# Clean-up of the vector engine's edge-pass helpers, together with an edge table and a semaphore from setup

A Trainium2 kernel in raw Bass, reviewed for correctness before it was run.

## The reference

~~~python
import numpy as np
import jax
import jax.numpy as jnp
def _softmax(x, axis=-1):
    return jax.nn.softmax(x, axis=axis)
def _gelu(x):
    return jax.nn.gelu(x, approximate=True)
def _silu(x):
    return jax.nn.silu(x)
def _sigmoid(x):
    return jax.nn.sigmoid(x)
def _layernorm(x, axis=-1, eps=1e-05):
    m = jnp.mean(x, axis=axis, keepdims=True)
    v = jnp.var(x, axis=axis, keepdims=True)
    return (x - m) / jnp.sqrt(v + eps)
def _scatter_add(tgt, idx, src, axis=0):
    return tgt.at[idx].add(src)
def _segment_sum(src, seg, n):
    return jax.ops.segment_sum(src, seg, n)
kernel_name = 'mk_gnn_preln_d4_gnn_r16_e114c2'
def setup_inputs(seed: int=0):
    np.random.seed(seed)
    _w = jnp.asarray
    def _rec_inputs():
        import jax
        import jax.numpy as jnp
        _gk = jax.random.key(seed)
        x = -0.000202 + 1 * jax.random.normal(jax.random.fold_in(_gk, 1), (6250, 128), jnp.float32)
        src = jax.random.randint(jax.random.fold_in(_gk, 2), (100000,), 0, 6250, jnp.int32)
        dst = jax.random.randint(jax.random.fold_in(_gk, 3), (100000,), 0, 6250, jnp.int32)
        _o = jnp.argsort(dst, stable=True)
        src = src[_o]
        dst = dst[_o]
        edge_attr_128 = jax.random.uniform(jax.random.fold_in(_gk, 13), (100000, 128), jnp.float32, 0.0, 1)
        edge_attr_3 = 0.000669165 + 0.999965 * jax.random.normal(jax.random.fold_in(_gk, 14), (100000, 3), jnp.float32)
        edge_weight = jax.random.uniform(jax.random.fold_in(_gk, 16), (100000,), jnp.float32, 0.0, 4.99999)
        return (x, src, dst, edge_attr_128, edge_attr_3, edge_weight)
    x, src, dst, edge_attr_128, edge_attr_3, edge_weight = _rec_inputs()
    def _L0_gnn_setup():
        import jax, jax.numpy as jnp
        import numpy as np
        N_NODES = 3125
        IN_DIM = 128
        OUT_DIM = 128
        N_EDGES = 50000
        key = jax.random.key(seed)
        k_x, k_e, k_ws, k_wn = jax.random.split(key, 4)
        x = jax.random.normal(k_x, (N_NODES, IN_DIM), dtype=jnp.float32)
        edge_index = jax.random.randint(k_e, (2, N_EDGES), 0, N_NODES, dtype=jnp.int64)
        lim = 1.0 / np.sqrt(IN_DIM)
        W_self = jax.random.uniform(k_ws, (OUT_DIM, IN_DIM), jnp.float32, -lim, lim)
        W_neigh = jax.random.uniform(k_wn, (OUT_DIM, IN_DIM), jnp.float32, -lim, lim)
        bias = jnp.zeros((OUT_DIM,), jnp.float32)
        return {'x': x, 'edge_index': edge_index, 'W_self': W_self, 'W_neigh': W_neigh, 'bias': bias}
    _L0_gnn_all = _L0_gnn_setup()
    _L0_gnn_in = {k: v for k, v in _L0_gnn_all.items() if k in ('W_self', 'W_neigh', 'bias')}
    del _L0_gnn_all
    def _L1_gnn_setup():
        import jax, jax.numpy as jnp
        import numpy as np
        IN_FEATS = 128
        OUT_FEATS = 128
        N_NODES = 1250
        N_EDGES = 40000
        R_MIN, R_MAX = (0.0, 5.0)
        LN2 = 0.6931471805599453
        def ssp(x):
            return jax.nn.softplus(x) - LN2
        key = jax.random.key(seed)
        ks = jax.random.split(key, 12)
        h = jax.random.normal(ks[0], (N_NODES, IN_FEATS), dtype=jnp.float32)
        edge_feat = jax.random.uniform(ks[1], (N_EDGES, IN_FEATS), dtype=jnp.float32)
        dist = jax.random.uniform(ks[2], (N_EDGES,), dtype=jnp.float32) * R_MAX
        src = jax.random.randint(ks[3], (N_EDGES,), 0, N_NODES)
        dst = jax.random.randint(ks[4], (N_EDGES,), 0, N_NODES)
        s = 0.1
        W1 = jax.random.normal(ks[5], (IN_FEATS, IN_FEATS), dtype=jnp.float32) * s
        b1 = jnp.zeros((IN_FEATS,), dtype=jnp.float32)
        W2 = jax.random.normal(ks[6], (IN_FEATS, IN_FEATS), dtype=jnp.float32) * s
        b2 = jnp.zeros((IN_FEATS,), dtype=jnp.float32)
        W3 = jax.random.normal(ks[7], (IN_FEATS, OUT_FEATS), dtype=jnp.float32) * s
        b3 = jnp.zeros((OUT_FEATS,), dtype=jnp.float32)
        return {'h': h, 'edge_feat': edge_feat, 'dist': dist, 'src': src, 'dst': dst, 'W1': W1, 'b1': b1, 'W2': W2, 'b2': b2, 'W3': W3, 'b3': b3}
    _L1_gnn_all = _L1_gnn_setup()
    _L1_gnn_in = {k: v for k, v in _L1_gnn_all.items() if k in ('W1', 'b1', 'W2', 'b2', 'W3', 'b3')}
    del _L1_gnn_all
    def _L2_gnn_setup():
        import jax, jax.numpy as jnp
        import numpy as np
        N_NODES = 6250
        N_EDGES = 100000
        D = 128
        N_LAYERS = 3
        def _sage_layer(x, src, dst, Wl, Wr, bias, n_nodes):
            msg_sum = jax.ops.segment_sum(x[src], dst, num_segments=n_nodes)
            cnt = jax.ops.segment_sum(jnp.ones((src.shape[0], 1), x.dtype), dst, num_segments=n_nodes)
            mean = msg_sum / jnp.maximum(cnt, 1.0)
            return mean @ Wl + x @ Wr + bias
        key = jax.random.key(seed)
        k1, k2, k3, k4, k5 = jax.random.split(key, 5)
        scale = 1.0 / np.sqrt(D)
        x = jax.random.normal(k1, (N_NODES, D), dtype=jnp.float32)
        edge_index = jax.random.randint(k2, (2, N_EDGES), 0, N_NODES, dtype=jnp.int64)
        W_agg = jax.random.normal(k3, (N_LAYERS, D, D), dtype=jnp.float32) * scale
        W_root = jax.random.normal(k4, (N_LAYERS, D, D), dtype=jnp.float32) * scale
        b = jax.random.normal(k5, (N_LAYERS, D), dtype=jnp.float32) * scale
        return {'x': x, 'edge_index': edge_index, 'W_agg': W_agg, 'W_root': W_root, 'b': b}
    _L2_gnn_all = _L2_gnn_setup()
    _L2_gnn_in = {k: v for k, v in _L2_gnn_all.items() if k in ('W_agg', 'W_root', 'b')}
    del _L2_gnn_all
    def _L3_gnn_setup():
        import jax, jax.numpy as jnp
        import numpy as np
        N, E, IN, H, ED = (3125, 50000, 128, 128, 3)
        EPS = 1e-05
        def _gat_conv(x, src, dst, ea, W, a_src, a_dst, We, a_edge, bias):
            n = x.shape[0]
            loops = jnp.arange(n, dtype=src.dtype)
            s = jnp.concatenate([src, loops])
            d = jnp.concatenate([dst, loops])
            ea_full = jnp.concatenate([ea, jnp.broadcast_to(ea.mean(0), (n, ea.shape[1]))], 0)
            h = x @ W
            al_s = h @ a_src
            al_d = h @ a_dst
            al_e = ea_full @ We @ a_edge
            alpha = jax.nn.leaky_relu(al_s[s] + al_d[d] + al_e, 0.2)
            amax = jax.ops.segment_max(alpha, d, num_segments=n)
            ex = jnp.exp(alpha - amax[d])
            denom = jax.ops.segment_sum(ex, d, num_segments=n)
            coef = ex / (denom[d] + 1e-16)
            out = jax.ops.segment_sum(h[s] * coef[:, None], d, num_segments=n)
            return out + bias
        def _bn(x, gamma, beta):
            mu = x.mean(0)
            var = ((x - mu) ** 2).mean(0)
            return (x - mu) * jax.lax.rsqrt(var + EPS) * gamma + beta
        key = jax.random.key(seed)
        ks = jax.random.split(key, 40)
        inp = {'x': jax.random.normal(ks[0], (N, IN), jnp.float32), 'edge_index': jax.random.randint(ks[1], (2, E), 0, N, dtype=jnp.int32), 'batch': jnp.zeros((N,), jnp.int32), 'edge_attr': jax.random.normal(ks[2], (E, ED), jnp.float32)}
        i = 3
        for l, cin in ((1, IN), (2, H), (3, H)):
            s = 1.0 / np.sqrt(cin)
            inp[f'W{l}'] = jax.random.normal(ks[i], (cin, H), jnp.float32) * s
            i += 1
            inp[f'as{l}'] = jax.random.normal(ks[i], (H,), jnp.float32) * 0.1
            i += 1
            inp[f'ad{l}'] = jax.random.normal(ks[i], (H,), jnp.float32) * 0.1
            i += 1
            inp[f'We{l}'] = jax.random.normal(ks[i], (ED, H), jnp.float32) * 0.5
            i += 1
            inp[f'ae{l}'] = jax.random.normal(ks[i], (H,), jnp.float32) * 0.1
            i += 1
            inp[f'b{l}'] = jnp.zeros((H,), jnp.float32)
            inp[f'g{l}'] = jnp.ones((H,), jnp.float32)
            inp[f'be{l}'] = jnp.zeros((H,), jnp.float32)
        return inp
    _L3_gnn_all = _L3_gnn_setup()
    _L3_gnn_in = {k: v for k, v in _L3_gnn_all.items() if k in ('W1', 'as1', 'ad1', 'We1', 'ae1', 'b1', 'g1', 'be1', 'W2', 'as2', 'ad2', 'We2', 'ae2', 'b2', 'g2', 'be2', 'W3', 'as3', 'ad3', 'We3', 'ae3', 'b3', 'g3', 'be3')}
    del _L3_gnn_all
    return {'x': x, 'src': src, 'dst': dst, 'edge_attr_128': edge_attr_128, 'edge_attr_3': edge_attr_3, 'edge_weight': edge_weight, 'L0_gnn_W_self': _L0_gnn_in['W_self'], 'L0_gnn_W_neigh': _L0_gnn_in['W_neigh'], 'L0_gnn_bias': _L0_gnn_in['bias'], 'L1_gnn_W1': _L1_gnn_in['W1'], 'L1_gnn_b1': _L1_gnn_in['b1'], 'L1_gnn_W2': _L1_gnn_in['W2'], 'L1_gnn_b2': _L1_gnn_in['b2'], 'L1_gnn_W3': _L1_gnn_in['W3'], 'L1_gnn_b3': _L1_gnn_in['b3'], 'L2_gnn_W_agg': _L2_gnn_in['W_agg'], 'L2_gnn_W_root': _L2_gnn_in['W_root'], 'L2_gnn_b': _L2_gnn_in['b'], 'L3_gnn_W1': _L3_gnn_in['W1'], 'L3_gnn_as1': _L3_gnn_in['as1'], 'L3_gnn_ad1': _L3_gnn_in['ad1'], 'L3_gnn_We1': _L3_gnn_in['We1'], 'L3_gnn_ae1': _L3_gnn_in['ae1'], 'L3_gnn_b1': _L3_gnn_in['b1'], 'L3_gnn_g1': _L3_gnn_in['g1'], 'L3_gnn_be1': _L3_gnn_in['be1'], 'L3_gnn_W2': _L3_gnn_in['W2'], 'L3_gnn_as2': _L3_gnn_in['as2'], 'L3_gnn_ad2': _L3_gnn_in['ad2'], 'L3_gnn_We2': _L3_gnn_in['We2'], 'L3_gnn_ae2': _L3_gnn_in['ae2'], 'L3_gnn_b2': _L3_gnn_in['b2'], 'L3_gnn_g2': _L3_gnn_in['g2'], 'L3_gnn_be2': _L3_gnn_in['be2'], 'L3_gnn_W3': _L3_gnn_in['W3'], 'L3_gnn_as3': _L3_gnn_in['as3'], 'L3_gnn_ad3': _L3_gnn_in['ad3'], 'L3_gnn_We3': _L3_gnn_in['We3'], 'L3_gnn_ae3': _L3_gnn_in['ae3'], 'L3_gnn_b3': _L3_gnn_in['b3'], 'L3_gnn_g3': _L3_gnn_in['g3'], 'L3_gnn_be3': _L3_gnn_in['be3']}
def reference(x, src, dst, edge_attr_128, edge_attr_3, edge_weight, L0_gnn_W_self, L0_gnn_W_neigh, L0_gnn_bias, L1_gnn_W1, L1_gnn_b1, L1_gnn_W2, L1_gnn_b2, L1_gnn_W3, L1_gnn_b3, L2_gnn_W_agg, L2_gnn_W_root, L2_gnn_b, L3_gnn_W1, L3_gnn_as1, L3_gnn_ad1, L3_gnn_We1, L3_gnn_ae1, L3_gnn_b1, L3_gnn_g1, L3_gnn_be1, L3_gnn_W2, L3_gnn_as2, L3_gnn_ad2, L3_gnn_We2, L3_gnn_ae2, L3_gnn_b2, L3_gnn_g2, L3_gnn_be2, L3_gnn_W3, L3_gnn_as3, L3_gnn_ad3, L3_gnn_We3, L3_gnn_ae3, L3_gnn_b3, L3_gnn_g3, L3_gnn_be3):
    import jax
    import jax.numpy as jnp
    def _L0_gnn_ref(x, edge_index, W_self, W_neigh, bias):
        import jax, jax.numpy as jnp
        import numpy as np
        N_NODES = 3125
        IN_DIM = 128
        OUT_DIM = 128
        N_EDGES = 50000
        n_nodes = x.shape[0]
        src, dst = (edge_index[0], edge_index[1])
        agg = jax.ops.segment_sum(x[src], dst, num_segments=n_nodes)
        count = jax.ops.segment_sum(jnp.ones((src.shape[0],), x.dtype), dst, num_segments=n_nodes)
        agg = agg / jnp.maximum(count, 1.0)[:, None]
        h = x @ W_self.T + agg @ W_neigh.T + bias
        return jax.nn.relu(h)
    def _L1_gnn_ref(h, edge_feat, dist, src, dst, W1, b1, W2, b2, W3, b3):
        import jax, jax.numpy as jnp
        import numpy as np
        IN_FEATS = 128
        OUT_FEATS = 128
        N_NODES = 1250
        N_EDGES = 40000
        R_MIN, R_MAX = (0.0, 5.0)
        LN2 = 0.6931471805599453
        def ssp(x):
            return jax.nn.softplus(x) - LN2
        n_nodes = h.shape[0]
        centers = jnp.linspace(R_MIN, R_MAX, IN_FEATS, dtype=jnp.float32)
        delta = (R_MAX - R_MIN) / (IN_FEATS - 1)
        coeff = -0.5 / (delta * delta)
        bf = jnp.exp(coeff * (dist[:, None] - centers[None, :]) ** 2)
        bf = ssp(bf @ W1 + b1)
        bf = ssp(bf @ W2 + b2)
        cut = jnp.where(dist < R_MAX, 0.5 * (jnp.cos(jnp.pi * dist / R_MAX) + 1.0), 0.0)
        msg = h[src] * edge_feat * bf * cut[:, None]
        agg = jax.ops.segment_prod(msg, dst, num_segments=n_nodes)
        out = ssp(agg @ W3 + b3)
        return out
    def _L2_gnn_ref(x, edge_index, W_agg, W_root, b):
        import jax, jax.numpy as jnp
        import numpy as np
        N_NODES = 6250
        N_EDGES = 100000
        D = 128
        N_LAYERS = 3
        def _sage_layer(x, src, dst, Wl, Wr, bias, n_nodes):
            msg_sum = jax.ops.segment_sum(x[src], dst, num_segments=n_nodes)
            cnt = jax.ops.segment_sum(jnp.ones((src.shape[0], 1), x.dtype), dst, num_segments=n_nodes)
            mean = msg_sum / jnp.maximum(cnt, 1.0)
            return mean @ Wl + x @ Wr + bias
        src, dst = (edge_index[0], edge_index[1])
        n = x.shape[0]
        for i in range(N_LAYERS - 1):
            x = _sage_layer(x, src, dst, W_agg[i], W_root[i], b[i], n)
            x = jax.nn.relu(x)
        x = _sage_layer(x, src, dst, W_agg[-1], W_root[-1], b[-1], n)
        return x
    def _L3_gnn_ref(x, edge_index, batch, edge_attr, W1, as1, ad1, We1, ae1, b1, g1, be1, W2, as2, ad2, We2, ae2, b2, g2, be2, W3, as3, ad3, We3, ae3, b3, g3, be3):
        import jax, jax.numpy as jnp
        import numpy as np
        N, E, IN, H, ED = (3125, 50000, 128, 128, 3)
        EPS = 1e-05
        def _gat_conv(x, src, dst, ea, W, a_src, a_dst, We, a_edge, bias):
            n = x.shape[0]
            loops = jnp.arange(n, dtype=src.dtype)
            s = jnp.concatenate([src, loops])
            d = jnp.concatenate([dst, loops])
            ea_full = jnp.concatenate([ea, jnp.broadcast_to(ea.mean(0), (n, ea.shape[1]))], 0)
            h = x @ W
            al_s = h @ a_src
            al_d = h @ a_dst
            al_e = ea_full @ We @ a_edge
            alpha = jax.nn.leaky_relu(al_s[s] + al_d[d] + al_e, 0.2)
            amax = jax.ops.segment_max(alpha, d, num_segments=n)
            ex = jnp.exp(alpha - amax[d])
            denom = jax.ops.segment_sum(ex, d, num_segments=n)
            coef = ex / (denom[d] + 1e-16)
            out = jax.ops.segment_sum(h[s] * coef[:, None], d, num_segments=n)
            return out + bias
        def _bn(x, gamma, beta):
            mu = x.mean(0)
            var = ((x - mu) ** 2).mean(0)
            return (x - mu) * jax.lax.rsqrt(var + EPS) * gamma + beta
        src, dst = (edge_index[0], edge_index[1])
        h = _gat_conv(x, src, dst, edge_attr, W1, as1, ad1, We1, ae1, b1)
        h = _bn(jax.nn.leaky_relu(h, 0.01), g1, be1)
        h = _gat_conv(h, src, dst, edge_attr, W2, as2, ad2, We2, ae2, b2)
        h = _bn(jax.nn.leaky_relu(h, 0.01), g2, be2)
        h = _gat_conv(h, src, dst, edge_attr, W3, as3, ad3, We3, ae3, b3)
        h = _bn(jax.nn.leaky_relu(h, 0.01), g3, be3)
        return h
    edge_index = jnp.stack([src, dst])
    batch0 = jnp.zeros((6250,), jnp.int32)
    h = jnp.maximum(_layernorm(x, axis=-1), 0.0)
    x = x + _L0_gnn_ref(h, edge_index, L0_gnn_W_self, L0_gnn_W_neigh, L0_gnn_bias)
    h = jnp.maximum(_layernorm(x, axis=-1), 0.0)
    x = x + _L1_gnn_ref(h, edge_attr_128, edge_weight, src, dst, L1_gnn_W1, L1_gnn_b1, L1_gnn_W2, L1_gnn_b2, L1_gnn_W3, L1_gnn_b3)
    h = jnp.maximum(_layernorm(x, axis=-1), 0.0)
    x = x + _L2_gnn_ref(h, edge_index, L2_gnn_W_agg, L2_gnn_W_root, L2_gnn_b)
    h = jnp.maximum(_layernorm(x, axis=-1), 0.0)
    x = x + _L3_gnn_ref(h, edge_index, batch0, edge_attr_3, L3_gnn_W1, L3_gnn_as1, L3_gnn_ad1, L3_gnn_We1, L3_gnn_ae1, L3_gnn_b1, L3_gnn_g1, L3_gnn_be1, L3_gnn_W2, L3_gnn_as2, L3_gnn_ad2, L3_gnn_We2, L3_gnn_ae2, L3_gnn_b2, L3_gnn_g2, L3_gnn_be2, L3_gnn_W3, L3_gnn_as3, L3_gnn_ad3, L3_gnn_We3, L3_gnn_ae3, L3_gnn_b3, L3_gnn_g3, L3_gnn_be3)
    return x
_drawn_inputs = setup_inputs
def setup_inputs(seed=0):
    import zlib
    import numpy as np
    out = dict(_drawn_inputs(seed))
    spreads = {'L0_gnn_bias': (0.0, 0.1),
     'L1_gnn_b1': (0.0, 0.8),
     'L1_gnn_b2': (0.0, 0.8),
     'L1_gnn_b3': (0.0, 0.1),
     'L3_gnn_b1': (0.0, 0.1),
     'L3_gnn_g1': (1.0, 0.2),
     'L3_gnn_be1': (0.0, 0.1),
     'L3_gnn_b2': (0.0, 0.1),
     'L3_gnn_g2': (1.0, 0.2),
     'L3_gnn_be2': (0.0, 0.1),
     'L3_gnn_b3': (0.0, 0.1),
     'L3_gnn_g3': (1.0, 0.2),
     'L3_gnn_be3': (0.0, 0.1)}
    factors = {'edge_attr_128': 8.0,
     'edge_weight': 8.0,
     'L1_gnn_W1': 8.0,
     'L1_gnn_W2': 8.0,
     'L1_gnn_W3': 8.0}
    for name, (base, spread) in spreads.items():
        noise = np.random.default_rng([zlib.crc32(name.encode()), seed]).standard_normal(out[name].shape)
        drawn = base * np.exp(spread * noise) if base else spread * noise
        out[name] = jnp.asarray(drawn.astype(out[name].dtype))
    for name, factor in factors.items():
        out[name] = (out[name] * factor).astype(out[name].dtype)
    return out
~~~

## The kernel before

This version passed the check below.

Parts that the change does not touch are left out, as marked.

~~~python
from contextlib import ExitStack
import numpy as np
import concourse.bass as bass
from concourse import mybir
ALU = mybir.AluOpType
ACT = mybir.ActivationFunctionType
F32 = mybir.dt.float32
I32 = mybir.dt.int32
BF16 = mybir.dt.bfloat16
AX = mybir.AxisListType
P = 128
N, E, D = 6250, 100000, 128
NT = -(-N // P)
NPAD = NT * P
NLAST = N - (NT - 1) * P
CH = 7
NCH = NT // CH
CW = CH * D
ET = 784
EPAD = ET * P
HT = 8
BT = 2 * HT
ITERS = ET // BT
BE = BT * P
HE = HT * P
BODY_HALVES = 2 * ITERS
TB = 112
NB = ET // TB
ACCW = 6400
SROWS = E - (P - 1) * ET
BIGPOS = float(1 << 20)
HUGE = 1.0e30
LN2 = 0.6931471805599453
R_MAX = 5.0
DELTA = R_MAX / (D - 1)
COEFF = -0.5 / (DELTA * DELTA)
EPS = 1e-5
MAGIC = 12582912.0
K = 8
SAGE = (0, 2, 3, 4)
GAT = (5, 6, 7)
def build(nc, a, out):
    ds = bass.ds
    with ExitStack() as ctx:
        def sb(name, shape, dt=F32):
            return ctx.enter_context(nc.sbuf_tensor(name, shape, dt))
        def sem(name):
            return ctx.enter_context(nc.semaphore(name))
        def sems(name, n):
            return [sem(f"{name}{i}") for i in range(n)]
        def dram(name, shape, dt=F32):
            return nc.dram_tensor(name, shape, dt, kind="Internal").ap()
        table = [dram("table0", (NPAD, D)), dram("table1", (NPAD, D))]
        seg_rows = dram("seg_rows", (NPAD, D))
        flats = dram("flats", (4, EPAD))
        flat_bf = dram("flat_bf", (10, EPAD), BF16)
        prod_rows = dram("prod_rows", (EPAD, D))
        first_of_tile = dram("first_of_tile", (ET,), I32)
        node_table = dram("node_table", (NPAD, 4))
        at_first = dram("at_first", (EPAD, 2))
        at_last = dram("at_last", (EPAD, 2))
        al_flat = dram("al_flat", (EPAD,))
        ex_flat = dram("ex_flat", (EPAD,))
        X = sb("X", [P, NT * D])
        H = sb("H", [P, ACCW])
        G = sb("G", [P, NT * D])
        T = sb("T", [P, NT * D])
        acc = sb("acc", [P, ACCW])
        rows = sb("rows", [P, BT, D])
        onehot = sb("onehot", [P, BT, D])
        idx_buf = sb("idx_buf", [P, BT], I32)
        meta_buf = sb("meta_buf", [P, BT * 3])
        iota_coli = sb("iota_coli", [P, 1], I32)
        src_t = sb("src_t", [P, ET], I32)
        srchi_t = sb("srchi_t", [P, ET])
        loc_t = sb("loc_t", [P, ET])
        loclast_t = sb("loclast_t", [P, ET])
        als_bf = sb("als_bf", [P, 3 * NT], BF16)
        ex_t = sb("ex_t", [P, ET])
        als_t = sb("als_t", [P, ET])
        same_s = sb("same_s", [P, ET])
        last_s = sb("last_s", [P, ET])
        seg0_row = sb("seg0_row", [1, ET], I32)
        vecs = sb("vecs", [P, 20 * D])
        mats = sb("mats", [P, 14 * D])
        iota_row = sb("iota_row", [P, D])
        iota_col = sb("iota_col", [P, 1])
        iota_int = sb("iota_int", [P, D], I32)
        ident = sb("ident", [P, P])
        before = sb("before", [P, P])
        ones = sb("ones", [P, P])
        ones_bf = sb("ones_bf", [3, P], BF16)
        pick_keep = sb("pick_keep", [6, P], BF16)
        pick_start = sb("pick_start", [6, P], BF16)
        rowmask = sb("rowmask", [P, 1])
        node_info = sb("node_info", [P, NT * 4])
        cmap = sb("cmap", [P, NT], I32)
        firstpos = sb("firstpos", [P, NT], I32)
        lastpos = sb("lastpos", [P, NT], I32)
        rcount = sb("rcount", [P, NT])
        small = sb("small", [P, 8 * NT])
        nd = sb("nd", [P, NT * 2])
        cols = sb("cols", [P, 64])
        edge_cols = sb("edge_cols", [P, 2], I32)
        carry_cols = sb("carry_cols", [P, 2])
        carry_row = sb("carry_row", [1, 4 * P])
        carry_in = sb("carry_in", [P, 1])
        bias_cols = sb("bias_cols", [P, 4])
        ids_int = sb("ids_int", [P, NT], I32)
        seg0_blk = sb("seg0_blk", [P, NB], I32)
        PS = ctx.enter_context(nc.psum_tensor("PS", [P, 8 * 512], F32))
        def bank(b, w=512):
            return PS[:, b * 512:b * 512 + w]
# ... lines 114 to 116 left out
        H3 = H[:, 0:NT * D].rearrange("p (t f) -> p t f", f=D)
        stage = onehot[:].rearrange("p a b -> p (a b)")
        stage_in, stage_mid = stage[:, 0:CW], stage[:, 1024:1024 + CW]
        stage_out = rows[:].rearrange("p a b -> p (a b)")[:, 0:CW]
# ... lines 121 to 126 left out
        def vec_nodes(i, tiles=NT):
            return vec(i).unsqueeze(1).broadcast_to([P, tiles, D])
        def mat(i):
            return mats[:, i * D:(i + 1) * D]
        VEC = ["L0_gnn_bias", "L1_gnn_b3", "L2_0", "L2_1", "L2_2"]
        for l in (1, 2, 3):
            VEC += [f"L3_gnn_as{l}", f"L3_gnn_ad{l}", f"L3_gnn_b{l}", f"L3_gnn_g{l}", f"L3_gnn_be{l}"]
        vsrc = {n: a[n] for n in VEC if not n.startswith("L2_")}
        for l in range(3):
            vsrc[f"L2_{l}"] = a["L2_gnn_b"][l, :]
        MAT = ["ws_raw", "wn_raw", "ws", "wn", "W1", "W2", "W3", "agg0", "agg1", "agg2",
# ... lines 138 to 145 left out
        V = {n: i for i, n in enumerate(VEC)}
        M = {n: i for i, n in enumerate(MAT)}
# ... lines 148 to 160 left out
        prod = wide(T, 2)
        scan_rows = onehot[:].rearrange("p a b -> p (a b)")
        filt = wide(H, 2)
        def real(i):
            return not isinstance(i, int) or 0 <= i < ITERS
        def wait(eng, semaphore, count):
            if not isinstance(count, int) or count > 0:
                eng.wait_ge(semaphore, count)
        def half(buf, h):
# ... lines 170 to 181 left out
        pos_i = acc[:, 5600:5600 + ET].bitcast(I32)
        dst_t, last_t, srcf_t = scan_tmp(T, 0), scan_tmp(T, 1), scan_tmp(T, 2)
        we_bc = G[:, 3 * ET:3 * ET + 9 * D]
        ae_bc = G[:, 3 * ET + 9 * D:3 * ET + 12 * D]
        wprod = G[:, 3 * ET + 12 * D:3 * ET + 21 * D]
        HALF_PI, NEGC, ASUM, VV, AMEAN, ALLSAME, NOLAST, PENALL, EPSC, TOTAL = 0, 1, 2, 5, 14, 17, 18, 19, 20, 21
        AMN, EDGE, THIRTY = 22, 25, 40
# ... lines 189 to 194 left out
        at_l = H[:, 0:2 * ET].rearrange("p (j c) -> p j c", c=2)
        hot_bf = onehot[:].rearrange("p a b -> p (a b)")[:, 0:BE // 2].bitcast(BF16)\
            .rearrange("p (h a b) -> p h a b", h=2, b=D)
        nd3 = nd[:].rearrange("p (t c) -> p t c", c=2)
# ... lines 199 to 239 left out
        gathered = sems("gathered", 2)
        onehot_ready = sems("onehot_ready", 2)
        multiplied = sems("multiplied", 2)
        added = sems("added", 2)
# ... lines 244 to 252 left out
        attr_in = sems("attr_in", 2)
        dist_bc = sem("dist_bc")
        squared = sem("squared")
        rbf_ready = sem("rbf_ready")
        z_ready = sems("z_ready", 2)
        clamped = sems("clamped", 2)
        exp_done = sems("exp_done", 2)
        ln_done = sems("ln_done", 2)
        soft_ready = sems("soft_ready", 2)
        msg_ready = sem("msg_ready")
        msg_turned = sem("msg_turned")
        msgf_ready = sem("msgf_ready")
        keep_bc = sem("keep_bc")
        start_bc = sem("start_bc")
        keep_ready = sem("keep_ready")
        start_ready = sem("start_ready")
        scanned = sem("scanned")
        scan_turned = sem("scan_turned")
        scan_copied = sem("scan_copied")
        prod_stored = sems("prod_stored", 2)
        ln_in = sem("ln_in")
        ln_out = sem("ln_out")
        var_ready = sem("var_ready")
        std_ready = sem("std_ready")
        sum_in = sem("sum_in")
        squares = sem("squares")
        sum_out = sem("sum_out")
        attr_space = sem("attr_space")
        attr_again = sem("attr_again")
        lo_in = sems("lo_in", 2)
        lo_bc = sems("lo_bc", 2)
        lo_hot = sems("lo_hot", 2)
        al_rows = sems("al_rows", 2)
        al_mask = sems("al_mask", 2)
        al_pick = sems("al_pick", 2)
        al_done = sems("al_done", 2)
        turn_in = sem("turn_in")
        turn_out = sem("turn_out")
        turn_blk = sem("turn_blk")
        al_stored = sem("al_stored")
        al_loaded = sem("al_loaded")
        first_in = sem("first_in")
        first_sc = sem("first_sc")
        first_ld = sem("first_ld")
        last_in = sem("last_in")
        last_st = sem("last_st")
        last_fill = sem("last_fill")
        last_ga = sem("last_ga")
        exp_in = sem("exp_in")
        exp_out = sem("exp_out")
        ex_stored = sem("ex_stored")
        ex_loaded = sem("ex_loaded")
        ex_turned = sem("ex_turned")
        self_in = sem("self_in")
        self_out = sem("self_out")
        carry_in_ready = sem("carry_in_ready")
        carry_rows = sem("carry_rows")
        carry_scanned = sem("carry_scanned")
        carry_cols_out = sem("carry_cols_out")
        out_ready = sem("out_ready")
        out_stored = sem("out_stored")
        by_chunks = {1: 0, 3: NCH, 4: 2 * NCH, 5: 3 * NCH, 6: 4 * NCH, 7: 5 * NCH}
        whole_inputs = {0: 1, 2: 2}
        table_parts = np.cumsum([1, NCH, 1] + 5 * [NCH]).tolist()
        turn = {k: k - (k > 1) for k in range(K)}
        def hold(eng):
            eng.nop(nofuse=True)
        def stepper(eng, own):
            count = {}
            def step(ins, s=own):
                count[s] = count.get(s, 0) + 1
                ins.then_inc(s, 1)
                eng.wait_ge(s, count[s])
# ... lines 326 to 329 left out
        def _(sp):
# ... lines 331 to 336 left out
            for dst, name in ((dst_i, "dst"), (src_i, "src"), (ew, "edge_weight")):
                load(dst[0:P - 1, :], a[name][0:head_e].rearrange("(p j) -> p j", j=ET))
                load(dst[P - 1:P, 0:SROWS], a[name][head_e:E].unsqueeze(0))
            load(edge_cols[1:P, 0:1], a["dst"][ET - 1:ET + (P - 2) * ET:ET].unsqueeze(1))
            load(edge_cols[0:P - 1, 1:2], a["dst"][ET:ET + (P - 2) * ET + 1:ET].unsqueeze(1))
            attr_head = a["edge_attr_3"][0:head_e, :].rearrange("(p j) c -> p (j c)", j=ET)
            attr_rest = a["edge_attr_3"][head_e:E, :].rearrange("(o j) c -> o (j c)", o=1)
# ... lines 344 to 347 left out
            for n, i in V.items():
                load(vec(i), vsrc[n].unsqueeze(0).broadcast_to([P, D]))
            for n in msrc:
                load(mat(M[n]), msrc[n])
            for l in range(3):
                load(gat_w[:, l * D:(l + 1) * D], a[f"L3_gnn_W{l + 1}"])
                load(we_bc[:, l * 3 * D:(l + 1) * 3 * D],
                     a[f"L3_gnn_We{l + 1}"].rearrange("(o c) f -> o (c f)", o=1).broadcast_to([P, 3 * D]))
                load(ae_bc[:, l * D:(l + 1) * D], a[f"L3_gnn_ae{l + 1}"].unsqueeze(0).broadcast_to([P, D]))
            load(bias_cols[:, 0:1], a["L1_gnn_b1"].unsqueeze(1))
            load(bias_cols[:, 1:2], a["L1_gnn_b2"].unsqueeze(1))
            assert len(sent) == LOADS
            sp.wait_ge(zeros_ready, 1)
            sp.dma_start(at_first.rearrange("(p j) c -> p (j c)", p=P), acc[:, 0:2 * ET]).then_inc(zeros_stored, 16)
# ... lines 362 to 374 left out
            sp.wait_ge(seg0_stored, 16)
            sp.dma_start(seg0_row[:], first_of_tile.unsqueeze(0)).then_inc(seg0_loaded, 16)
            def index_load(k, i, h):
                sp.wait_ge(gathered[h], i * (16 * HT) + k * (ITERS * 16 * HT))
                sp.dma_start(idx_buf[:, h * HT:(h + 1) * HT], src_t[:, ds(i * BT + h * HT, HT)])\
                    .then_inc(idx_loaded[h], 16)
            def distances(i, h):
                wait(sp, dist_bc, i * 2 + h - 1)
                sp.dma_start(half(dist_row, h), flat_bf[0:3, ds(i * BE + h * HE, HE)]).then_inc(dist_in[h], 16)
            def attributes(i, h):
                wait(sp, msg_ready, i * 2 + h - 1)
                e = i * BE + h * HE
                tiles = HT if not isinstance(i, int) else min(HT, (E - e) // P)
                sp.dma_start(half(attr, h)[:, 0:tiles * D].rearrange("p (t f) -> p t f", f=D),
                             a["edge_attr_128"][ds(e, tiles * P), :].rearrange("(t p) f -> p t f", p=P))\
                    .then_inc(attr_in[h], 16)
                if tiles < HT:
# ... lines 392 to 394 left out
            def store_products(i, h):
                if real(i):
                    sp.wait_ge(scan_copied, i * 2 + h + 1)
                    sp.dma_start(prod_rows[ds(i * BE + h * HE, HE), :].rearrange("(t p) f -> p t f", p=P),
                                 half(scan_rows, h).rearrange("p (t f) -> p t f", f=D)).then_inc(prod_stored[h], 16)
            def product_transfers(i):
                for h in range(2):
# ... lines 402 to 406 left out
                    wait(sp, start_bc, i * 2 + h - 1)
                    sp.dma_start(half(cut_row, h), flat_bf[3:9, ds(i * BE + h * HE, HE)]).then_inc(cut_in_row[h], 16)
            def store_chunk(k, c, rows3):
                sp.dma_start(table[k % 2][c * CH * P:(c + 1) * CH * P, :].rearrange("(t p) f -> p t f", p=P),
                             rows3[:, c * CH:(c + 1) * CH, :]).then_inc(table_stored, 16)
            for k in range(K):
                if k in GAT:
# ... lines 414 to 420 left out
                    with sp.Fori(0, ITERS) as i:
                        for h in range(2):
                            sp.wait_ge(lo_bc[h], i + l * ITERS)
                            sp.dma_start(lo_row[:, h * 1024:(h + 1) * 1024], flat_bf[9:10, ds(i * BE + h * 1024, 1024)])\
                                .then_inc(lo_in[h], 16)
                    sp.wait_ge(turn_blk, l + 1)
# ... lines 427 to 464 left out
                with sp.Fori(0, NCH) as i:
                    sp.wait_ge(c_copied, i + 1 + turn[k] * NCH)
                    sp.dma_start(seg_rows[ds(i * (CH * P), CH * P), :].rearrange("(t p) f -> p t f", p=P),
                                 stage_out.rearrange("p (t f) -> p t f", f=D)).then_inc(c_stored, 16)
                if k == 0:
# ... lines 470 to 479 left out
        def _(pool):
# ... lines 481 to 495 left out
            for k in range(K):
# ... lines 497 to 537 left out
                for t in range(NT):
                    if t == 0 or (t + 1) % CH == 0:
                        pool.wait_ge(c_stored, 16 * min(NCH, (t + 1) // CH + 1) + turn[k] * (NCH * 16))
                    pool.indirect_dma_start(G3[:, t, :], None, seg_rows, at(cmap[:, t:t + 1])).then_inc(node_rows[t // CH], 16)
        @block.scalar
        def _(s):
# ... lines 544 to 567 left out
            def stage_rows(k):
                s.wait_ge(h_ready, whole_inputs[k])
                with s.Fori(0, NCH) as i:
                    s.wait_ge(p_turned, i + k * NCH)
                    hold(s)
                    nc.scalar.activation(stage_in, H[:, ds(i * CW, CW)], ACT.Copy).then_inc(p_staged, 1)
                    stage_turned(k, i)
            def stage_products():
# ... lines 576 to 580 left out
            def stage_segments(k):
                for h in range(2):
                    s.wait_ge(added[h], (turn[k] + 1) * (ITERS * HT))
                with s.Fori(0, NCH) as i:
                    s.wait_ge(c_product, i + turn[k] * NCH)
                    hold(s)
                    nc.scalar.activation(stage_in, acc[:, ds(i * CW, CW)], ACT.Copy).then_inc(c_staged, 1)
            def product_slot(i, h):
                i0, m0 = i + 1, (i + 1) * 2 + h
# ... lines 590 to 674 left out
        def _(pe):
# ... lines 676 to 724 left out
            def edge_pass(k):
                with pe.Fori(0, ITERS) as i:
                    for h in range(2):
                        pe.wait_ge(gathered[h], (i + 1) * (16 * HT) + k * (ITERS * 16 * HT))
                        pe.wait_ge(onehot_ready[h], i + 1 + turn[k] * ITERS)
                        pe.wait_ge(added[h], i * HT + turn[k] * (ITERS * HT))
                        if k == 0:
# ... lines 732 to 754 left out
            def turn_messages(i, h):
                if real(i):
# ... lines 757 to 760 left out
                    last.then_inc(msg_turned, 1)
            def spread_cutoffs(i, h, pick, after, done):
                if real(i):
                    pe.wait_ge(cut_in_row[h], (i + 1) * 16)
                    pe.wait_ge(after, i * 2 + h + 1)
                    for q in (2 * h, 2 * h + 1):
                        last = mm(bank(4 + q), pick[:], cut_row[:, q * 512:(q + 1) * 512], start=True, stop=True)
                    last.then_inc(done, 1)
            def turn_scans(i, h):
                if real(i):
# ... lines 771 to 871 left out
        def _(v):
            tt, ts, stt = nc.vector.tensor_tensor, nc.vector.tensor_scalar, nc.vector.scalar_tensor_tensor
            copy, memset, reduce = nc.vector.tensor_copy, nc.vector.memset, nc.vector.tensor_reduce
            scan, recip = nc.vector.tensor_tensor_scan, nc.vector.reciprocal
# ... lines 876 to 895 left out
            v.wait_ge(consts, CONSTS)
            step(copy(iota_row[:], iota_int[:]))
            step(copy(iota_col[:], iota_coli[:]))
            step(ts(col(NEGC), iota_col[:], -DELTA, None, ALU.mult))
            v.wait_ge(loads, 16 * LOADS)
            step(copy(dst_f, dst_i))
# ... lines 902 to 915 left out
            step(ts(w0, ew, 0.1, MAGIC, ALU.mult, ALU.add))
            step(ts(w0, w0, -MAGIC, None, ALU.add))
            stt(w0, ew, 0.1, w0, ALU.mult, ALU.subtract).then_inc(cut_in, 1)
            def in_parts(parts, x):
                step(copy(parts[0], x))
# ... lines 921 to 923 left out
                step(copy(parts[2], x))
            step(ts(w2.bitcast(I32), src_i, P - 1, None, ALU.bitwise_and))
            step(copy(bf[:, 9, :], w2.bitcast(I32)))
            v.wait_ge(cut_out, 1)
            step(ts(cut_s, w1, 0.5, 0.5, ALU.mult, ALU.add))
            step(ts(w2, ew, R_MAX, None, ALU.is_lt))
            step(tt(cut_s, cut_s, w2, ALU.mult))
            step(tt(w2, cut_s, same_s[:], ALU.mult))
            step(tt(cut_s, cut_s, first_s, ALU.mult))
            in_parts([bf[:, q, :] for q in (0, 1, 2)], ew)
            in_parts([bf[:, q, :] for q in (3, 4, 5)], w2)
            in_parts([bf[:, q, :] for q in (6, 7, 8)], cut_s)
            for l in range(3):
                step(tt(wprod[:, 3 * l * D:3 * (l + 1) * D].rearrange("p (c f) -> p c f", c=3),
                        we_bc[:, 3 * l * D:3 * (l + 1) * D].rearrange("p (c f) -> p c f", c=3),
                        ae_bc[:, l * D:(l + 1) * D].unsqueeze(1).broadcast_to([P, 3, D]), ALU.mult))
            step(reduce(col(VV, 9), wprod.rearrange("p (c f) -> p c f", f=D), AX.X, ALU.add))
            for l in range(3):
                for q, w in enumerate((f"L3_gnn_as{l + 1}", f"L3_gnn_ad{l + 1}")):
                    step(tt(wprod[:, (2 * l + q) * D:(2 * l + q + 1) * D], gat_w[:, l * D:(l + 1) * D], vec(V[w]), ALU.mult))
            step(reduce(gat_a[:], wprod[:, 0:6 * D].rearrange("p (c f) -> p c f", f=D), AX.X, ALU.add))
            v.wait_ge(pre_out, 1)
            step(ts(col(AMN, 3), PS[:, 1536:1539], 1.0 / E, None, ALU.mult))
            for l in range(3):
                step(tt(col(EDGE + 2, 3), col(AMN, 3), col(VV + 3 * l, 3), ALU.mult))
                step(reduce(col(AMEAN + l), col(EDGE + 2, 3), AX.X, ALU.add))
            step(copy(mats[:, M["ws"] * D:(M["wn"] + 1) * D], PS[:, 0:2 * D]))
            step(stt(bias_cols[:, 1:2], PS[:, 512:513], -LN2, bias_cols[:, 1:2], ALU.mult, ALU.add))
            step(ts(bias_cols[:, 2:4], bias_cols[:, 0:2], -1.0, 30.0, ALU.mult, ALU.add))
            step(copy(col(TOTAL), PS[:, 1024:1025]))
            step(ts(seg_s, seg_s, col(TOTAL), None, ALU.add), flats_ready)
            v.wait_ge(blocks_loaded, 64)
            step(copy(small[0:TB, 0:NB], blocks[:, 0, :, 0]))
            copy(seg0_blk[0:TB, :], small[0:TB, 0:NB]).then_inc(seg0_ready, 1)
            tt(blocks[:, 0, :, :], blocks[:, 0, :, :], small[0:TB, 0:NB].unsqueeze(2).broadcast_to([TB, NB, P]),
               ALU.subtract).then_inc(loc_ready, 1)
            for q, dst in enumerate((loc_t[:], dst_t, last_t, srcf_t)):
                base = 2048 + (q % 2) * 1024
                v.wait_ge(tiles_turned, q + 1)
                step(copy(dst[:, 0:4 * TB], PS[:, base:base + 4 * TB]))
                step(copy(dst[:, 4 * TB:ET], PS[:, base + 512:base + 512 + 3 * TB]), tiles_copied)
            step(stt(loclast_t[:], loc_t[:], 1.0, last_t, ALU.add, ALU.mult))
            step(ts(loclast_t[:], loclast_t[:], -1.0, None, ALU.add))
            step(copy(src_t[:], srcf_t))
            step(ts(srcf_t.bitcast(I32), src_t[:], 7, None, ALU.arith_shift_right))
            step(copy(srchi_t[:], srcf_t.bitcast(I32)))
            meta3 = meta_t.rearrange("p (e c) -> p e c", c=3)
            step(tt(meta3[:, :, 0], dst_t, last_t, ALU.mult))
            step(copy(srcf_t, pos_i))
            step(tt(meta3[:, :, 1], srcf_t, last_t, ALU.mult))
            step(memset(meta3[:, :, 2:3], 1.0), tiles_ready)
            def layer_input(k):
                step(reduce(stat0, X3, AX.X, ALU.add))
                step(ts(stat0, stat0, -1.0 / D, None, ALU.mult))
                step(tt(H3, X3, stat0.unsqueeze(2).broadcast_to([P, NT, D]), ALU.add))
                sq = acc[:, 0:NT * D]
                step(tt(sq, H[:, 0:NT * D], H[:, 0:NT * D], ALU.mult))
                reduce(stat1, sq.rearrange("p (t f) -> p t f", f=D), AX.X, ALU.add).then_inc(var_ready, 1)
                v.wait_ge(std_ready, vars_done(1))
                step(recip(stat1, stat1))
                step(stt(H3, H3, 0.0, stat1.unsqueeze(2).broadcast_to([P, NT, D]), ALU.max, ALU.mult), h_ready)
            def normalize(x, scratch, mean, var, h):
                tiles = [P, CH, D]
                step(reduce(mean, x, AX.X, ALU.add))
                step(ts(mean, mean, -1.0 / D, None, ALU.mult))
                step(tt(h, x, mean.unsqueeze(2).broadcast_to(tiles), ALU.add))
                step(tt(scratch, h, h, ALU.mult))
                reduce(var, scratch, AX.X, ALU.add).then_inc(var_ready, 1)
                v.wait_ge(std_ready, vars_done(1))
                step(recip(var, var))
                step(stt(h, h, 0.0, var.unsqueeze(2).broadcast_to(tiles), ALU.max, ALU.mult), h_chunks)
            def chunk_product(k, c):
                v.wait_ge(p_product, c + 1 + k * NCH)
                copy(T[:, c * CW:(c + 1) * CW], PS[:, 1024:1024 + CW]).then_inc(p_done, 1)
            n_vars = 0
            def vars_done(n):
                nonlocal n_vars
                n_vars += n
                return n_vars
            def rows_product(k):
                with v.Fori(0, NCH) as i:
                    v.wait_ge(p_product, i + 1 + k * NCH)
                    hold(v)
                    copy(T[:, ds(i * CW, CW)], PS[:, 1024:1024 + CW]).then_inc(p_done, 1)
                v.wait_ge(p_done, NCH + k * NCH)
            def zero_acc(k):
                step(memset(acc[:], 1.0 if k == 1 else 0.0))
            def make_onehot(k, i, h, loc):
                if k in GAT:
                    hold(v)
                    for j in range(HT):
                        e = i * BT + (h * HT + j)
                        last = ts(onehot[:, h * HT + j, :], iota_row[:], loc[:, ds(e, 1)], ex_t[:, ds(e, 1)],
                                  ALU.is_equal, ALU.mult)
                    last.then_inc(onehot_ready[h], 1)
                else:
                    onehot_tiles(i, h * HT, HT, loc, onehot_ready[h])
            def onehot_tiles(i, j, n, loc, done):
                last = tt(onehot[:, j:j + n, :], iota_row[:].unsqueeze(1).broadcast_to([P, n, D]),
                          loc[:, ds(i * BT + j, n)].unsqueeze(2).broadcast_to([P, n, D]), ALU.is_equal)
                if done is not None:
                    last.then_inc(done, 1)
            def add_windows(i, h, sums, after, first, between=()):
                between = list(between)
                for j in range(HT):
                    for windows, dst, done, before_pass in sums:
                        at = dst[:, ds(first[j], D)]
                        if j in after:
                            v.wait_ge(*after[j])
                        if j == 0:
                            v.wait_ge(done[1 - h], (i + h) * HT + before_pass)
                        else:
                            v.wait_ge(done[h], i * HT + j + before_pass)
                        tt(at, at, windows[:, j * D:(j + 1) * D], ALU.add).then_inc(done[h], 1)
                    if j < len(between):
                        between[j]()
            seg_regs = [v.alloc_register(f"segment{j}") for j in range(HT)]
            def tile_segments(i, h):
                v.load(seg_regs, seg0_row[0:1, ds(i * BT + h * HT, HT)])
                return [v.snap(r, min_val=0, max_val=ACCW - D) for r in seg_regs]
            def edge_pass(k):
                def add_half(i, h):
                    first = tile_segments(i, h)
                    ready = {0: (multiplied[h], i + 1 + turn[k] * ITERS)}
                    sums = [(PS[:, h * 1024:(h + 1) * 1024], acc, added, turn[k] * ITERS * HT)]
                    if k == 0:
                        sums.append((PS[0:3, 2048 + h * 1024:2048 + (h + 1) * 1024], macc, meta_added, 0))
                    add_windows(i, h, sums, ready, first)
                for h in range(2):
                    make_onehot(k, 0, h, loc_t)
                with v.Fori(0, ITERS - 1) as i:
                    for h in range(2):
                        add_half(i, h)
                        v.wait_ge(multiplied[h], i + 1 + turn[k] * ITERS)
                        make_onehot(k, i + 1, h, loc_t)
                for h in range(2):
                    add_half(ITERS - 1, h)
            def messages(i, h):
                if real(i):
                    v.wait_ge(attr_in[h], (i + 1) * 16 + (16 if isinstance(i, int) and i == ITERS - 1 and h else 0))
                    v.wait_ge(gathered[h], (i + 1) * (16 * HT) + 1 * (ITERS * 16 * HT))
                    wait(v, msg_turned, i * 2 + h - 1)
                    hold(v)
                    tt(half(msg0, h), half(attr, h), rows[:, h * HT:(h + 1) * HT, :].rearrange("p a b -> p (a b)"),
                       ALU.mult).then_inc(msg_ready, 1)
            def softplus(n, i, h):
                if real(i):
                    v.wait_ge(ln_done[n], i * 2 + h + 1)
                    stt(half(filt if n else rbf, h), banks(h), bias_cols[:, n:n + 1], half(lnp, h), ALU.add, ALU.max)\
                        .then_inc(soft_ready[n], 1)
            def feature_messages(i, h):
                v.wait_ge(msg_turned, i * 2 + h + 1)
                v.wait_ge(soft_ready[1], i * 2 + h + 1)
                wait(v, scanned, i * 2 + h - 1)
                hold(v)
                stt(half(msgf, h), half(filt, h), -LN2, banks(2 + h), ALU.add, ALU.mult).then_inc(msgf_ready, 1)
            def cutoffs(i, h, out, spread, done):
                v.wait_ge(spread, i * 2 + h + 1)
                tt(half(out, h), half(msgf, h), banks(2 + h), ALU.mult).then_inc(done, 1)
            def running_products(i, h):
                v.wait_ge(start_ready, i * 2 + h + 1)
# ... lines 1085 to 1118 left out
            def segment_facts():
# ... lines 1120 to 1122 left out
                step(copy(info3[:, :, 0], ids_int[:]))
                step(stt(info3[:, :, 1], info3[:, :, 2], 1.0, info3[:, :, 3], ALU.add, ALU.subtract))
                step(ts(stat0, info3[:, :, 3], 0.0, BIGPOS, ALU.is_equal, ALU.mult))
                step(tt(stat0, stat0, facts[:, :, 0], ALU.add))
                step(copy(cmap[:], stat0), info_ready)
            def node_facts():
                v.wait_ge(info_loaded, 16)
                step(copy(firstpos[:], info3[:, :, 1]))
                step(copy(lastpos[:], info3[:, :, 2]))
                step(ts(rcount[:], info3[:, :, 3], 1.0, None, ALU.max))
                step(recip(rcount[:], rcount[:]))
                step(copy(cmap[:], info3[:, :, 0]), info_cols)
            def chunk(buf3, c):
                return buf3[:, c * CH:(c + 1) * CH, :]
            def mean_layer(k):
                for c in range(NCH):
                    g = chunk(G3, c)
                    v.wait_ge(node_rows[c], (k + 1) * CH * 16)
                    step(tt(g, g, rcount[:, c * CH:(c + 1) * CH].unsqueeze(2).broadcast_to([P, CH, D]), ALU.mult))
                    step(tt(g, g, chunk(T3, c), ALU.add))
                    step(tt(g, g, vec_nodes(bias_vec[k], CH), ALU.add))
                    x = chunk(X3, c)
                    if k == 0:
                        step(stt(x, g, 0.0, x, ALU.max, ALU.add))
                    elif k == 4:
                        step(tt(x, g, x, ALU.add))
                    else:
                        step(ts(chunk(H3, c), g, 0.0, None, ALU.max), h_chunks)
                    if k in (0, 4):
                        w = slice(c * CH, (c + 1) * CH)
# ... lines 1153 to 1158 left out
            def product_layer():
                step(tt(T3, T3, vec_nodes(bias_vec[1]), ALU.add))
                ts(G[:], T[:], 30.0, None, ALU.min).then_inc(ln_in, 1)
                v.wait_ge(ln_out, 1)
                step(tt(T[:], T[:], G[:], ALU.max))
                step(stt(X[:], T[:], -LN2, X[:], ALU.add, ALU.add))
            n_carry = 0
            def linked_scan(dst, d0, d1, ops, whole, start, backward=False):
# ... lines 1167 to 1185 left out
            def attention(k):
# ... lines 1187 to 1192 left out
                step(tt(self_n, als_n, ald_n, ALU.add))
                step(ts(self_n, self_n, col(AMEAN + l), None, ALU.add))
                step(stt(self_n, self_n, 0.2, self_n, ALU.mult, ALU.max))
                step(copy(stat0, als_n))
                in_parts([als_bf[:, q * NT:(q + 1) * NT] for q in range(3)], stat0)
                step(copy(nd3[:, :, 0], ald_n))
                step(copy(nd3[:, :, 1], self_n), first_in)
                def make_lo(i, h):
# ... lines 1201 to 1203 left out
                    ts(hot_bf[:, h, :, :].rearrange("p a b -> p (a b)"), PS[:, h * 1024:(h + 1) * 1024], iota_col[:],
                       None, ALU.is_equal).then_inc(lo_hot[h], 1)
                def pick(i, h):
                    at = l * ITERS + i
                    mask = Hs[h][:, 0:HT * NT].rearrange("p (t c) -> p t c", c=NT)
                    cand = PS[:, (4 + h) * 512:(4 + h) * 512 + HT * NT].rearrange("p (t c) -> p t c", c=NT)
                    v.wait_ge(al_done[h], at)
                    tt(mask, iota_row[:, 0:NT].unsqueeze(1).broadcast_to([P, HT, NT]),
                       srchi_t[:, ds(i * BT + h * HT, HT)].unsqueeze(2).broadcast_to([P, HT, NT]), ALU.is_equal)\
                        .then_inc(al_mask[h], 1)
                    v.wait_ge(al_mask[h], at + 1)
# ... lines 1215 to 1218 left out
                    hold(v)
                    reduce(als_t[:, ds(i * BT + h * HT, HT)], mask, AX.X, ALU.add).then_inc(al_done[h], 1)
                make_lo(0, 0)
                with v.Fori(0, ITERS - 1) as i:
# ... lines 1223 to 1231 left out
                v.wait_ge(attr_again, 32 * (l + 1))
                step(ts(Gs[5], attr3[:, :, 0], col(VV + 3 * l), None, ALU.mult))
                for c in (1, 2):
                    step(stt(Gs[5], attr3[:, :, c], col(VV + 3 * l + c), Gs[5], ALU.mult, ALU.add))
                v.wait_ge(first_ld, 16 * (l + 1))
                add, spread = (ALU.add, ALU.max), (ALU.mult, ALU.add)
# ... lines 1238 to 1241 left out
                step(tt(Gs[0], Gs[0], Gs[5], ALU.add))
                step(stt(Gs[0], Gs[0], 0.2, Gs[0], ALU.mult, ALU.max))
                step(ts(Gs[5], same_s[:], -1.0, HUGE, ALU.add, ALU.mult))
                step(scan(*linked_scan(Gs[6], Gs[5], Gs[0], add, col(PENALL), -HUGE)))
# ... lines 1246 to 1335 left out
CONSTS = 9
LOADS = 12 + 20 + 11 + 9 + 2
_NAMES = ["x", "src", "dst", "edge_attr_128", "edge_attr_3", "edge_weight", "L0_gnn_W_self", "L0_gnn_W_neigh",
# ... lines 1339 to 1341 left out
def kernel(**inputs):
# ... lines 1343 to 1346 left out
    for name in _NAMES:
        x = np.ascontiguousarray(inputs[name])
        arrays[f"in_{name}"] = x
        aps[name] = nc.dram_tensor(f"in_{name}", x.shape, mybir.dt.from_np(x.dtype), kind="ExternalInput").ap()
    out = nc.dram_tensor("out_x", (N, D), F32, kind="ExternalOutput").ap()
# ... lines 1352 to 1355 left out
~~~

## The change

The change takes out state and helper parameters that the current edge pass no longer needs: the `loclast_t` table with the two vector instructions that build it, the `turn_in` semaphore, and the `between` hook of `add_windows`. The one-hot helper `onehot_tiles` is folded into `make_onehot`, its only remaining caller. The arithmetic of every layer should stay the same, with 3136 bytes per partition and one semaphore given back.

~~~diff
--- before.py
+++ after.py
@@ -73,9 +73,8 @@
         iota_coli = sb("iota_coli", [P, 1], I32)
         src_t = sb("src_t", [P, ET], I32)
         srchi_t = sb("srchi_t", [P, ET])
         loc_t = sb("loc_t", [P, ET])
-        loclast_t = sb("loclast_t", [P, ET])
         als_bf = sb("als_bf", [P, 3 * NT], BF16)
         ex_t = sb("ex_t", [P, ET])
         als_t = sb("als_t", [P, ET])
         same_s = sb("same_s", [P, ET])
@@ -285,9 +284,8 @@
         al_rows = sems("al_rows", 2)
         al_mask = sems("al_mask", 2)
         al_pick = sems("al_pick", 2)
         al_done = sems("al_done", 2)
-        turn_in = sem("turn_in")
         turn_out = sem("turn_out")
         turn_blk = sem("turn_blk")
         al_stored = sem("al_stored")
         al_loaded = sem("al_loaded")
@@ -961,10 +959,8 @@
                 base = 2048 + (q % 2) * 1024
                 v.wait_ge(tiles_turned, q + 1)
                 step(copy(dst[:, 0:4 * TB], PS[:, base:base + 4 * TB]))
                 step(copy(dst[:, 4 * TB:ET], PS[:, base + 512:base + 512 + 3 * TB]), tiles_copied)
-            step(stt(loclast_t[:], loc_t[:], 1.0, last_t, ALU.add, ALU.mult))
-            step(ts(loclast_t[:], loclast_t[:], -1.0, None, ALU.add))
             step(copy(src_t[:], srcf_t))
             step(ts(srcf_t.bitcast(I32), src_t[:], 7, None, ALU.arith_shift_right))
             step(copy(srchi_t[:], srcf_t.bitcast(I32)))
             meta3 = meta_t.rearrange("p (e c) -> p e c", c=3)
@@ -1016,16 +1012,12 @@
                         last = ts(onehot[:, h * HT + j, :], iota_row[:], loc[:, ds(e, 1)], ex_t[:, ds(e, 1)],
                                   ALU.is_equal, ALU.mult)
                     last.then_inc(onehot_ready[h], 1)
                 else:
-                    onehot_tiles(i, h * HT, HT, loc, onehot_ready[h])
-            def onehot_tiles(i, j, n, loc, done):
-                last = tt(onehot[:, j:j + n, :], iota_row[:].unsqueeze(1).broadcast_to([P, n, D]),
-                          loc[:, ds(i * BT + j, n)].unsqueeze(2).broadcast_to([P, n, D]), ALU.is_equal)
-                if done is not None:
-                    last.then_inc(done, 1)
-            def add_windows(i, h, sums, after, first, between=()):
-                between = list(between)
+                    tt(onehot[:, h * HT:(h + 1) * HT, :], iota_row[:].unsqueeze(1).broadcast_to([P, HT, D]),
+                       loc[:, ds(i * BT + h * HT, HT)].unsqueeze(2).broadcast_to([P, HT, D]), ALU.is_equal)\
+                        .then_inc(onehot_ready[h], 1)
+            def add_windows(i, h, sums, after, first):
                 for j in range(HT):
                     for windows, dst, done, before_pass in sums:
                         at = dst[:, ds(first[j], D)]
                         if j in after:
@@ -1034,10 +1026,8 @@
                             v.wait_ge(done[1 - h], (i + h) * HT + before_pass)
                         else:
                             v.wait_ge(done[h], i * HT + j + before_pass)
                         tt(at, at, windows[:, j * D:(j + 1) * D], ALU.add).then_inc(done[h], 1)
-                    if j < len(between):
-                        between[j]()
             seg_regs = [v.alloc_register(f"segment{j}") for j in range(HT)]
             def tile_segments(i, h):
                 v.load(seg_regs, seg0_row[0:1, ds(i * BT + h * HT, HT)])
                 return [v.snap(r, min_val=0, max_val=ACCW - D) for r in seg_regs]
~~~

## The check

The check is the build for the chip, then a run in the instruction-level simulator with its race detector on. The run must end, and the outputs must be finite and agree with the reference within bounds. The ways it can end:

A. it passes
B. a data race: two accesses to the same memory (SBUF, PSUM or DRAM) that nothing orders, a PSUM bank conflict among them
C. a semaphore race: a wait that different increments can meet, or an increment or clear that is not ordered with a wait and can change what the wait sees
D. deadlock or hang: instructions wait on each other for ever, whether the build finds the cycle, the simulator stops, or the run times out
E. NaN or inf turns up in an output or on the way
F. wrong values: finite, but they differ from the reference by more than the check allows
G. a read of memory that was never written or still holds another tile's data, or an access out of bounds
H. the build refuses the kernel: no space, an operand or instruction that the hardware rules do not allow, or a check of the builder such as low-precision accumulation
I. the chip stops the program with an error

## The review, before the run

**Names that disappear.** This is the place that deserves the least trust, because parts of the file are not shown.
- `loclast_t` is written only by the two removed `step` calls. Every visible `make_onehot` call passes `loc_t`.
- Layer 1, the natural user of a "last row" table, goes through `prod_rows`, `lastpos` and `scan_rows`. Its `onehot` buffer is used as scan storage.
- `add_windows` has one visible call, `add_windows(i, h, sums, ready, first)`: five positional arguments and no `between`.
- `turn_in` has no visible wait or increment. In the attention layer `al_done` already reports that `als_t` is complete, and `turn_out` and `turn_blk` remain.
- A hidden use of `loclast_t` or `turn_in` would stop the build with a NameError. A hidden wait on `turn_in` could not have passed before without a matching increment, so wait and increment would both have to be hidden.

**Vector step counts.** `stepper` keeps `count[s]` per semaphore in Python, and each `step` waits for the value just reached. Two fewer steps lower every later wait on the vector's own semaphore by two, and the increments fall by the same two. The visible cross-engine signals (`tiles_copied`, `tiles_ready`, `h_ready`, `info_ready`) are passed explicitly and keep separate counts. No removed step carried one of them.

**Ordering lost with the two instructions.** The removed pair read `loc_t` and `last_t` and wrote only `loclast_t`.
- Just before it, each half of each table is copied by a `step`: the first half waits on the own semaphore, the second on `tiles_copied`. All four tables are therefore complete before `step(copy(src_t[:], srcf_t))`.
- The later read of `last_t` in `tt(meta3[:, :, 0], dst_t, last_t, ALU.mult)` is covered by the same waits.
- The later overwrite `copy(srcf_t, pos_i)` follows stepped reads of `srcf_t`. No edge depended on the removed pair.

**Inlined one-hot.** The old call had `j = h * HT` and `n = HT`.
- The new output `onehot[:, h * HT:(h + 1) * HT, :]`, the broadcasts `[P, HT, D]` and the index `ds(i * BT + h * HT, HT)` give the same access patterns.
- `done` was always `onehot_ready[h]`, never None, so one increment per call remains.
- `ITERS` is 784 / 16 = 49. Each pass gives 1 prologue call plus 48 loop calls, 49 per half. PE waits for `i + 1 + turn[k] * ITERS`, at most 49 in pass 0, and the counts carry over.
- The one-hot buffer is rebuilt only after `v.wait_ge(multiplied[h], i + 1 + turn[k] * ITERS)`, which is unchanged. The GAT branch is untouched.

**Window additions.** With `between` empty, the deleted `if j < len(between)` never fired.
- `added[h]` still rises 8 per trip, 392 per pass. `stage_segments` waits for `(turn[k] + 1) * 392`.
- For `h = 0` the first addition waits for `done[1] >= 8i`. For `h = 1` it waits for `done[0] >= 8(i + 1)`. Overlapping dynamic windows in `acc` stay serial, as do those in `macc` for `k == 0`.
- PSUM windows `h * 1024` and `2048 + h * 1024`, with their release through `added` and `meta_added`, are unchanged.

**Memory layout.** Removing `[P, 784]` fp32 moves later SBUF tensors down by 3136 bytes, which is 98 × 32, so 4-byte alignment and bitcasts hold. Space only shrinks. Nothing visible addresses one tensor through another's range; the overlays (`stage`, `hot_bf`, `pos_i`, `we_bc`) are slices within their own tensor. One fewer semaphore cannot breach the limit.

**Uninitialised reads.** No surviving visible code reads `loclast_t`. `src_t`, `srchi_t`, `loc_t` and `meta_t` are written as before.

**Numerics.** No surviving instruction changes operands, constants or dtype, so the results should be the same as in the version that passed.

**Chances.** A 94%, B 1%, C 0.5%, D 1%, E 0.5%, F 0.5%, G 0.5%, H 1.5%, I 0.5%.

Forecast: A

## The result

The version passed the check.

## Which parts matter

Each of these was run through the same check:

- the change without its part at lines 77 to 77 (from `loclast_t = sb("loclast_t", [P, ET])`) of the kernel before: passed the check
- the change without its part at lines 289 to 289 (from `turn_in = sem("turn_in")`) of the kernel before: passed the check
- the change without its part at lines 1020 to 1027 (from `onehot_tiles(i, h * HT, HT, loc, onehot_ready[h])`) of the kernel before: passed the check

## Why

The change removes things that nothing else uses, and rewrites one call so that it produces the same instruction. The run passed.

**Removed names.** `loclast_t` was written by two `step` calls, and the visible `make_onehot` calls pass `loc_t`. `turn_in` has no printed wait or increment. Dropping only the declaration while a use remained would have raised a NameError when the Python was traced. The full version built and ran, so nothing reached during tracing still needs these names, nor `onehot_tiles` or `between`.

Two runs put one declaration back each, the `loclast_t` tensor and the `turn_in` semaphore. Both passed, so the SBUF space and the semaphore make no difference to the check in either state.

**The two removed steps.** They read `loc_t` and `last_t` and wrote only `loclast_t`. Each `step` runs `count[s] = count.get(s, 0) + 1`, then increments and waits for that value. With two steps fewer, increments and expected values fall together.

The order the next lines need comes from elsewhere. The tables are filled by `step(copy(dst[:, 0:4 * TB], ...))`, which waits on the vector engine's own semaphore, and by a second `step` that waits on `tiles_copied`. So `step(copy(src_t[:], srcf_t))` and `tt(meta3[:, :, 0], dst_t, last_t, ALU.mult)` read finished data.

Had the cut also taken the second copy, which carries `tiles_copied`, the last 3 × 112 columns of each table would have gone unwritten, and any wait for the old count would have been left short.

**The inlined one-hot.** The old call was `onehot_tiles(i, h * HT, HT, loc, onehot_ready[h])`. Substituting `j = h * HT` and `n = HT` gives the new output slice, the same `ds(i * BT + h * HT, HT)` index, and one increment per call.

Per pass and half there is one prologue call and 48 calls in `v.Fori(0, ITERS - 1)`, 49 in all. PE waits for `i + 1 + turn[k] * ITERS`, with `i` from 0 to 48, so the counts meet.

Losing `h * HT` in the index would have matched half 1 against half 0's local rows and given wrong values. Losing `.then_inc(onehot_ready[h], 1)` would have hung the first non-GAT pass. PE stops at `pe.wait_ge(onehot_ready[h], ...)` before its matmuls, and the vector engine, after its prologue one-hots, stops at the `multiplied[h]` wait that those matmuls must satisfy.

The third run kept the old helper and the old `add_windows` signature, and passed too. The helper form and the inlined form are therefore interchangeable as far as the check can tell.

**Window additions.** The only printed call gives five arguments, so `between` was empty there and the deleted test never fired. The ordering of overlapping windows stays with `done[1 - h]` at `j == 0` and `done[h]` otherwise. Each half still adds 49 × 8 = 392 per pass, and `stage_segments` waits for `(turn[k] + 1)` times that.

**What is not settled.** In every run of the change above, whole or in part, the two `step` calls and the `between[j]()` lines are gone; the kernel before had both and passed, but putting back only one of them was not run. No bitwise comparison with the earlier output is shown, so identical results rest on reading the operands. The slips described here were not run.

## On a chip

A simulator pass does not show how the engines' real timing behaves; a run on a chip is not run. The Trainium skill, on its page "VectorE: DVE Perf Modes", says that a same-engine read after write with no semaphore between can read stale data, and the surviving setup code keeps its `step` waits between such pairs. That last point rests on the code as printed.

## The review in hindsight

The forecast was right. Two steps decided it. One was the substitution of `j = h * HT` and `n = HT` into the old helper, which showed the same access patterns and one `onehot_ready[h]` increment per call. The other was the observation that the removed pair wrote only `loclast_t` and carried no cross-engine signal.

The review placed the least trust in names that might still be used elsewhere, and that was the right place to doubt. The build of the full version closes it.

Its reading that the shift in layout does no harm agrees with the run that kept the `loclast_t` allocation, which passed as well. Its 49 increments per half and pass, and its 392 additions, agree with the loops as printed.

## What to carry to other kernels

When a clean-up deletes instructions, check for each one whether it carried a semaphore increment or was the only wait between two accesses to the same memory; a helper that counts waits as it emits increments adjusts its own counts, but it does not restore a named signal or an ordering that went with the deleted instruction. When a helper is inlined, substitute the actual arguments and compare the output slice, the index and the increment. Where a kernel orders one engine against itself with semaphores, keep those waits: the Trainium skill ("VectorE: DVE Perf Modes") warns that program order alone does not make such a read safe.
